# A change to a kernel

A Trainium2 kernel in Tile for eight cores. Each change is traced through the code before it is run; then its result is given, and at the end why.

## The inputs

From the reference program:

~~~python
kernel_name = 'mk_macaron_d1_jaxref_r4_af0282'
~~~

The reference program's inputs, by name, type and shape, before any split over the cores:

~~~text
L0_attn_X: bfloat16 [4, 512, 512]
L0_attn_ln_w: bfloat16 [512]
L0_attn_ln_b: bfloat16 [512]
L0_attn_W_in: bfloat16 [512, 1536]
L0_attn_W_out: bfloat16 [512, 512]
L0_ffn_gate_w: bfloat16 [512, 64]
L0_ffn_bias: bfloat16 [64]
L0_ffn_w_gate: bfloat16 [64, 512, 192]
L0_ffn_w_up: bfloat16 [64, 512, 192]
L0_ffn_w_down: bfloat16 [64, 192, 512]
L0_ffn_ws_gate: bfloat16 [512, 192]
L0_ffn_ws_up: bfloat16 [512, 192]
L0_ffn_ws_down: bfloat16 [192, 512]
~~~

## The kernel

This version passes the check below.

~~~python
import numpy as np
import concourse.bass as bass
from concourse import mybir
from concourse.kernels.custom_comms.operand import DstId, remote_transfer
from concourse.libnrt import (
    TRN2_NUM_CORES_PER_NODE,
    PhysicalAddress,
    get_dma_mask_from_physical,
    logical_to_physical_core_id,
)
A = mybir.AluOpType
AF = mybir.ActivationFunctionType
AX = mybir.AxisListType
BF = mybir.dt.bfloat16
F32 = mybir.dt.float32
F16 = mybir.dt.float16
I32 = mybir.dt.int32
U32 = mybir.dt.uint32
ALL = [list(range(8))]
M8 = ("core_a", "core_b", "hbm")
def input_shard_spec():
    return {
        "L0_attn_X": (("core_a", "core_b"), "hbm", None),
        "L0_ffn_w_gate": (M8, None, None),
        "L0_ffn_w_up": (M8, None, None),
        "L0_ffn_w_down": (M8, None, None),
    }
def _consts():
    p = np.arange(128)
    ident = np.eye(128)
    upper = (p[:, None] < p[None, :]).astype(np.float64)
    ones = np.ones((128, 128))
    i = np.arange(16)
    tok = (1 + 2 * p[:, None, None] + (256 * (i // 2) + i % 2)[None, :, None] + np.zeros((1, 1, 8))).reshape(128, 128)
    S = np.zeros((128, 8, 8, 12))
    for hi in range(12):
        for e in range(8):
            for lo in range(8):
                S[hi * 8 + e, lo, lo, hi] = 1
    S = S.reshape(128, 768)
    diag = np.zeros((128, 8))
    for hi in range(12):
        for e in range(8):
            diag[hi * 8 + e, e] = 1
    return np.concatenate([ident, upper, ones, tok, S, diag], 1).astype(np.float16)
def _rope():
    inv = 1.0 / 10000.0 ** (np.arange(0, 16, 2) / 16.0)
    ang = np.arange(512)[:, None] * inv[None, :]
    cos = np.repeat(np.cos(ang), 2, axis=1)
    sin = np.stack([-np.sin(ang), np.sin(ang)], axis=-1).reshape(512, 16)
    tab = np.concatenate([cos, sin], 1)
    return np.concatenate([tab, tab / np.sqrt(32.0)], 0).astype(np.float32)
def _partners():
    plans = []
    for slot in range(2):
        phys = [logical_to_physical_core_id(lg, slot, trn_type="TRN2") for lg in range(TRN2_NUM_CORES_PER_NODE)]
        plans.append({phys[lg]: phys[lg ^ 1] for lg in range(TRN2_NUM_CORES_PER_NODE)})
    assert plans[0] == plans[1]
    for a, b in plans[0].items():
        assert a // 8 == b // 8 and get_dma_mask_from_physical(a, b) == 0xFFFF
    return plans[0]
def _pair_swap(tc, dst, src, stream):
    partner = _partners()
    with tc.collective(replica_groups=ALL, shared_outs=[dst], sems=2, stream=stream) as cc:
        passed = cc.remote_sem_update_broadcast(cc.sems[1]).ins
        for arm in tc.SwitchCoreId([mybir.EngineType.Pool], n=TRN2_NUM_CORES_PER_NODE):
            pa = PhysicalAddress.from_phys(partner[arm.pa.phys])
            cc.remote_dma_fused([remote_transfer(dst_ids=[DstId(rid=pa.rid, pnc=pa.pnc)], dma_engine_mask=0xFFFF,
                                                 remote_sem=cc.sems[0].sem, src=src, dst=dst)])
        cc.wait_inc(cc.sems[0], 16, acquire=[dst])
        cc.wait_inc(cc.sems[1], passed.remote_sem_inc(), acquire=[dst])
def _to_first(tc, cc, sems, dst, src):
    for arm in tc.SwitchCoreId([mybir.EngineType.Pool], n=2 * TRN2_NUM_CORES_PER_NODE):
        r = arm.logical % 8
        chip = [logical_to_physical_core_id(arm.logical - r + k, arm.node_id_4, trn_type="TRN2") for k in range(8)]
        assert chip[r] == arm.pa.phys
        masks = [get_dma_mask_from_physical(p, chip[0]) for p in chip]
        for sem, d, x in zip(sems, dst, src):
            if r:
                pa = PhysicalAddress.from_phys(chip[0])
                cc.remote_dma_fused([remote_transfer(dst_ids=[DstId(rid=pa.rid, pnc=pa.pnc)], dma_engine_mask=masks[r],
                                                     remote_sem=sem.sem, src=x, dst=d[:, r])])
            else:
                cc.wait_inc(sem, sum(bin(m).count("1") for m in masks[1:]), acquire=[d])
def kernel(tc, ins, outs):
    nc = tc.nc
    X = ins["L0_attn_X"].rearrange("b s d -> (b s) d")
    out = outs[0].rearrange("b s d -> (b s) d")
    pid = nc.partition_id()
    cst_d = nc.inline_tensor(_consts(), name="cst_tab")
    identb_d = nc.inline_tensor(np.eye(128).astype(mybir.dt.np(BF)), name="identb_tab")
    rope_d = nc.inline_tensor(_rope(), name="rope_tab")
    with (
        tc.manual_schedule(engines={mybir.EngineType.SP, mybir.EngineType.Pool, mybir.EngineType.DVE}),
        tc.sbuf_pool(name="w", bufs=1) as wp,
        tc.sbuf_pool(name="act", bufs=1) as ap,
        tc.sbuf_pool(name="work", bufs=2) as wk,
        tc.tile_pool(name="dram", bufs=1, space=bass.MemoryType.DRAM) as dp,
    ):
        x0b = ap.tile([128, 2, 512], BF, name="x0b")
        xv = X.rearrange("(p t) d -> p t d", t=2)
        identb = wp.tile([128, 128], BF, name="identb")
        nc.sync.dma_start(out=x0b[:, 0], in_=xv[:, 0])
        nc.scalar.dma_start(out=x0b[:, 1], in_=xv[:, 1])
        nc.sync.dma_start(out=identb[:], in_=identb_d[:, :])
        cst = wp.tile([128, 4 * 128 + 768 + 8], F16, name="cst")
        nc.scalar.dma_start(out=cst[:], in_=cst_d[:, :])
        ident = cst[:, 0:128]
        upper = cst[:, 128:256]
        ones = cst[:, 256:384]
        tokc = cst[:, 384:512]
        Ssel = cst[0:96, 512:1280].rearrange("p (l s) -> p l s", l=8)
        diag = cst[0:96, 1280:1288]
        gw = wp.tile([128, 4, 64], BF, name="gw")
        nc.sync.dma_start(out=gw[:], in_=ins["L0_ffn_gate_w"].rearrange("(p c) e -> p c e", c=4))
        biasb = wp.tile([128, 64], BF, name="biasb")
        nc.sync.dma_start(out=biasb[:], in_=ins["L0_ffn_bias"][:].unsqueeze(0).broadcast_to([128, 64]))
        wsg = wp.tile([128, 4, 192], BF, name="wsg")
        wsu = wp.tile([128, 4, 192], BF, name="wsu")
        wsd = wp.tile([96, 2, 512], BF, name="wsd")
        nc.sync.dma_start(out=wsg[:], in_=ins["L0_ffn_ws_gate"].rearrange("(p c) f -> p c f", c=4))
        nc.sync.dma_start(out=wsu[:], in_=ins["L0_ffn_ws_up"].rearrange("(p c) f -> p c f", c=4))
        nc.sync.dma_start(out=wsd[:], in_=ins["L0_ffn_ws_down"].rearrange("(p c) d -> p c d", c=2))
        lnwb = wp.tile([128, 2, 4], BF, name="lnwb")
        nc.sync.dma_start(out=lnwb[:, 0], in_=ins["L0_attn_ln_w"].rearrange("(p c) -> p c", c=4))
        nc.sync.dma_start(out=lnwb[:, 1], in_=ins["L0_attn_ln_b"].rearrange("(p c) -> p c", c=4))
        wg = [wp.tile([128, 4, 192], BF, name=f"wg{e}") for e in range(8)]
        wu = [wp.tile([128, 4, 192], BF, name=f"wu{e}") for e in range(8)]
        wd = [wp.tile([128, 2, 512], BF, name=f"wd{e}") for e in range(8)]
        wgv = ins["L0_ffn_w_gate"].rearrange("e (p c) f -> e p c f", c=4)
        wuv = ins["L0_ffn_w_up"].rearrange("e (p c) f -> e p c f", c=4)
        wdv = ins["L0_ffn_w_down"].rearrange("e (p c) d -> e p c d", c=2)
        zt = wp.tile([128, 512], F16, name="zt")
        nc.gpsimd.memset(zt[:], 0.0)
        ybuf = {f: dp.tile([2240, 512], F16, name=f"y{f}") for f in "12"}
        paced = []
        def load(out, in_, pace=5, after=None):
            d = nc.sync.dma_start(out=out, in_=in_)
            if after is not None:
                tc.add_manual_dep(d.ins, after.ins.name, mybir.DependencyInfo(mybir.DependencyClass.Sync, mybir.DependencyReason.DATA), reason="hold back")
            if pace:
                if len(paced) >= pace:
                    tc.add_manual_dep(d.ins, paced[-pace], mybir.DependencyInfo(mybir.DependencyClass.Sync, mybir.DependencyReason.DATA), reason="pace")
                paced.append(d.ins.name)
        def load_expert(e, after=None):
            pace = 5 if e else 0
            load(wg[e][:], wgv[e], pace, after)
            load(wu[e][:], wuv[e], pace)
            load(wd[e][0:96], wdv[e], pace)
        def zero(f, h):
            y = ybuf[f]
            load(y[256 * h:256 * h + 256].rearrange("(p q) d -> p q d", q=2), zt[:].unsqueeze(1).broadcast_to([128, 2, 512]), 4)
            if h == 7:
                load(y[2048:2240].rearrange("(p q) d -> p q d", q=2), zt[0:96].unsqueeze(1).broadcast_to([96, 2, 512]), 4)
        load_expert(0)
        win = wp.tile([128, 4, 1536], BF, name="win")
        wout = wp.tile([128, 4, 512], BF, name="wout")
        ropeK = wp.tile([128, 2, 32], F32, name="ropeK")
        Qm = wp.tile([128, 4, 4, 256], F16, name="Qm")
        hz = [wp.tile([128, 2, 96], F16, name=f"hz{k}") for k in range(3)]
        ropeQ = wp.tile([128, 2, 32], F32, name="ropeQ")
        def load_win(k, after):
            load(win[:, :, k * 512:(k + 1) * 512], ins["L0_attn_W_in"].rearrange("(p c) f -> p c f", c=4)[:, :, k * 512:(k + 1) * 512], after=after)
        def load_attn(after):
            load(ropeK[:], rope_d[bass.ds((pid % 2) * 256, 256), :].rearrange("(p t) f -> p t f", t=2))
            load(ropeQ[:], rope_d[bass.ds((pid % 2) * 256 + 512, 256), :].rearrange("(p t) f -> p t f", t=2))
            load_win(0, after)
            load_win(2, None)
            wv = ins["L0_attn_W_out"].rearrange("(c p) d -> p c d", p=128)
            for h in range(2):
                load(wout[:, 2 * h:2 * h + 2], wv[:, 2 * h:2 * h + 2])
        iotaHi = wp.tile([128, 1, 12, 8], F16, name="iotaHi")
        iotaLo = wp.tile([128, 8, 128], F16, name="iotaLo")
        dumi = wp.tile([96, 8], F32, name="dumi")
        mhalf = wp.tile([128, 4], F32, name="mhalf")
        nc.vector.memset(mhalf[:], -0.5)
        bias = wp.tile([128, 1, 64], F32, name="bias")
        bmin = wp.tile([128, 1], F32, name="bmin")
        lnw = wp.tile([128, 2, 4], F32, name="lnw")
        fins = ap.tile([128, 2, 8, 512], BF, name="fins")
        wgu = [fins[:, 0, e].rearrange("p (c k) -> p c k", c=4) for e in range(8)]
        def reload(e):
            load(wd[e][:, 0], ins["L0_ffn_w_down"][e, 0:128])
            load(wd[e][:, 1], ins["L0_ffn_w_down"][e, 64:192])
            load(wgu[e][:, :, 64:128], wgv[e, :, :, 128:192])
            load(wgu[e][:, :, 0:64], wuv[e, :, :, 128:192])
        dum = wp.tile([1, 4], F32, name="dum")
        nc.vector.memset(dum[:], 0.0)
        def table(func, dep=None):
            nc.scalar.activation(dum[0:1, 1:2], dum[0:1, 0:1] if dep is None else dep, func, scale=0.0)
        table(AF.Silu)
        v3 = lambda a: a.rearrange("p (g e) -> p g e", e=8)
        class Front:
            def __init__(f, tag):
                f.tag = tag
                f.raw = tag == "1"
                if f.raw:
                    f.lgs = wk.tile([128, 2, 64], F32, name="lgs", tag="lgs")
                    f.csum = wk.tile([128, 64], F32, name="csum", tag="csum")
                f.xh = ap.tile([128, 2, 512], F16, name="xh" + tag, tag="xh")
                f.th = wk.tile([128, 2, 64], F32, name="th", tag="th")
                f.st = wk.tile([128, 2, 6], F32, name="st" + tag, tag="st")
                f.mv = ap.tile([128, 2, 2], F32, name="mv" + tag, tag="mv")
                f.ve = ap.tile([128, 2], F32, name="ve" + tag, tag="ve")
                f.rs = ap.tile([128, 2], F32, name="rs" + tag, tag="rs")
                f.xT = ap.tile([128, 4, 256], F16, name="xT" + tag, tag="xT")
                f.sb = wk.tile([128, 2, 64], F32, name="sb", tag="sb")
                f.g8 = wk.tile([128, 16, 8], F32, name="g8", tag="g8")
                f.gs = wk.tile([128, 2, 8], F32, name="gs", tag="gs")
                f.gm8 = wk.tile([128, 2, 8], F32, name="gm8", tag="gm8")
                f.tmp = wk.tile([128, 2, 64], F32, name="tmp", tag="tmp")
                f.t8 = wk.tile([128, 2, 8], F32, name="t8", tag="t8")
                f.mk = wk.tile([128, 8, 2, 8], F16, name="mk", tag="mk")
                f.mki = None
            def raw_logits(f):
                xr = ap.tile([128, 4, 256], BF, name="xr")
                with tc.psum_pool(name="psR", bufs=2) as ps:
                    for t in range(2):
                        pt = ps.tile([128, 4, 128], BF, name="ptr", tag="ptr")
                        for c in range(4):
                            nc.tensor.transpose(pt[:, c], x0b[:, t, c::4], identb[:])
                        nc.scalar.copy(xr[:, :, t * 128:(t + 1) * 128], pt[:])
                    lg = ps.tile([128, 2, 64], F32, name="lg", tag="lg", bufs=1)
                    cs = ps.tile([128, 64], F32, name="cs", tag="cs", bufs=1)
                    for c in range(4):
                        nc.tensor.matmul(cs[:], lhsT=ones, rhs=gw[:, c], start=(c == 0), stop=(c == 3))
                    nc.scalar.activation(f.csum[:], cs[:], AF.Copy, scale=-0.5)
                    for t in range(2):
                        for c in range(4):
                            nc.tensor.matmul(lg[:, t], lhsT=xr[:, c, t * 128:(t + 1) * 128], rhs=gw[:, c], start=(c == 0), stop=(c == 3))
                    nc.scalar.activation(f.lgs[:], lg[:], AF.Copy, scale=0.5)
            def stats(f, x, t):
                nc.vector.bn_stats(f.st[:, t], x)
                nc.vector.bn_aggr(f.mv[:, t], f.st[:, t])
                nc.vector.tensor_scalar(f.ve[:, t:t + 1], f.mv[:, t, 1:2], 1e-5, None, op0=A.add)
                nc.gpsimd.tensor_tensor(f.rs[:, t:t + 1], in0=f.ve[:, t:t + 1], in1=mhalf[:, 0:1], op=A.pow)
            def raw_tanh(f, t):
                nc.vector.scalar_tensor_tensor(f.lgs[:, t], in0=f.csum[:], scalar=f.mv[:, t, 0:1], in1=f.lgs[:, t], op0=A.mult, op1=A.add)
                nc.scalar.activation(f.th[:, t], f.lgs[:, t], AF.Tanh, scale=f.rs[:, t:t + 1])
            def rows(f, x, t):
                nc.vector.tensor_scalar(f.xh[:, t], x, f.mv[:, t, 0:1], f.rs[:, t:t + 1], op0=A.subtract, op1=A.mult)
            def xpose(f, ps, t, tag):
                pt = ps.tile([128, 4, 128], F16, name="pt", tag=tag)
                for c in range(4):
                    nc.tensor.transpose(pt[:, c], f.xh[:, t, c::4], ident)
                nc.scalar.copy(f.xT[:, :, t * 128:(t + 1) * 128], pt[:])
            def logits(f, lg, t):
                for c in range(4):
                    nc.tensor.matmul(lg, lhsT=f.xT[:, c, t * 128:(t + 1) * 128], rhs=gw[:, c], start=(c == 0), stop=(c == 3))
            def gate1(f, t):
                nc.vector.scalar_tensor_tensor(f.sb[:, t], in0=f.th[:, t], scalar=0.5, in1=bias[:, 0], op0=A.mult, op1=A.add)
                for g in range(8):
                    nc.vector.max(f.g8[:, 8 * t + g], f.sb[:, t, 8 * g:8 * g + 8])
            def gate2(f, ts):
                for t in ts:
                    nc.vector.tensor_tensor(f.gs[:, t], in0=f.g8[:, 8 * t:8 * t + 8, 0], in1=f.g8[:, 8 * t:8 * t + 8, 1], op=A.add)
                for t in ts:
                    nc.vector.max(f.gm8[:, t], f.gs[:, t])
                for t in ts:
                    nc.vector.scalar_tensor_tensor(v3(f.tmp[:, t]), in0=f.gs[:, t].unsqueeze(2).broadcast_to([128, 8, 8]), scalar=f.gm8[:, t, 3:4],
                                                   in1=v3(f.sb[:, t]), op0=A.is_ge, op1=A.mult)
                for t in ts:
                    nc.vector.max(f.t8[:, t], f.tmp[:, t])
                for t in ts:
                    f.mki = nc.vector.tensor_scalar(f.mk[:, :, t], v3(f.tmp[:, t]), f.t8[:, t, 5:6], None, op0=A.is_ge)
        def front1():
            f = Front("1")
            f.raw_logits()
            for t in range(2):
                f.stats(x0b[:, t], t)
            for t in range(2):
                f.raw_tanh(t)
            for t in range(2):
                f.rows(x0b[:, t], t)
            nc.vector.tensor_reduce(bmin[:], biasb[:], axis=AX.X, op=A.min)
            nc.vector.tensor_scalar(bias[:, 0], biasb[:], bmin[:, 0:1], 1.5, op0=A.subtract, op1=A.add)
            nc.vector.tensor_copy(lnw[:], lnwb[:])
            nc.gpsimd.iota(iotaHi[:], pattern=[[0, 1], [1, 12], [0, 8]], base=0, channel_multiplier=0, allow_small_or_imprecise_dtypes=True)
            nc.gpsimd.iota(iotaLo[:], pattern=[[1, 8], [0, 128]], base=0, channel_multiplier=0, allow_small_or_imprecise_dtypes=True)
            nc.gpsimd.iota(dumi[:], pattern=[[0, 4], [96, 2]], base=2049, channel_multiplier=1, allow_small_or_imprecise_dtypes=True)
            with tc.psum_pool(name="psA", bufs=2) as ps:
                for t in range(2):
                    f.xpose(ps, t, "pt")
            for t in range(2):
                f.gate1(t)
            f.gate2(range(2))
            return f
        def ffn(x, tag, f, hook=lambda ps, x, t: None):
            with tc.psum_pool(name="psG" + tag, bufs=1) as psG:
                return ffn_(x, tag, f, psG, hook)
        def ffn_(x, tag, f, psG, hook):
            raw = f.raw
            xh, xT, th, tmp, t8, mk, mki = f.xh, f.xT, f.th, f.tmp, f.t8, f.mk, f.mki
            xg = dp.tile([2048, 512], F16, name="xg" + tag)
            rcm = ap.tile([128, 8, 2, 8], F16, name="rcm" + tag, tag="rcm")
            rcw = ap.tile([128, 8, 2, 8], F16, name="rcw" + tag, tag="rcw")
            hs = ap.tile([96, 2, 256], F16, name="hs" + tag, tag="hs")
            if True:
                sg_ = wk.tile([128, 2, 64], F32, name="s", tag="s")
                wm = wk.tile([128, 2, 64], F32, name="wm", tag="wm")
                ws = wk.tile([128, 2], F32, name="wsum", tag="wsum")
                wr = wk.tile([128, 2], F32, name="wr", tag="wr")
                ww_ = wk.tile([128, 8, 2, 8], F16, name="wsnd", tag="wsnd")
                xgt = [xg[:].rearrange("(R p t) d -> t R p d", p=128, t=2)[t] for t in range(2)]
                with tc.collective(replica_groups=ALL, shared_outs=[*xgt, rcm[:], rcw[:]], sems=4, stream="xg") as cc:
                    got = []
                    def rows(t):
                        inc = cc.remote_dma_broadcast_einops(xgt[t], xh[:, t], remote_sem=cc.sems[t], repeat="R p f -> S R p f")
                        got.append((cc.sems[t], inc, xgt[t]))
                    def route(k, dst, src):
                        inc = cc.remote_dma_broadcast_einops(
                            dst[:].rearrange("p R t e -> p R (t e)"), src[:].rearrange("p S t e -> p S (t e)"),
                            remote_sem=cc.sems[k], rearrange="R p S f -> S p R f")
                        got.append((cc.sems[k], inc, dst[:]))
                    rows(0)
                    nc.gpsimd.tensor_scalar(sg_[:], th[:], 0.5, 0.5, op0=A.mult, op1=A.add)
                    for t in range(2):
                        nc.vector.scalar_tensor_tensor(wm[:, t], in0=tmp[:, t], scalar=t8[:, t, 5:6], in1=sg_[:, t], op0=A.is_ge, op1=A.mult, accum_out=ws[:, t:t + 1])
                    nc.vector.reciprocal(wr[:], ws[:])
                    for t in range(2):
                        nc.vector.tensor_scalar(ww_[:, :, t], v3(wm[:, t]), wr[:, t:t + 1], 1.25, op0=A.mult, op1=A.mult)
                    route(2, rcm, mk)
                    rows(1)
                    route(3, rcw, ww_)
                    for sem, inc, dst in got:
                        cc.wait_inc(sem, inc, acquire=[dst])
                if raw:
                    load_expert(1, mki)
                    for h in range(8):
                        zero("1", h)
                    for e in range(2, 8):
                        load_expert(e)
                sgs = wk.tile([96, 2, 256], F16, name="sgs", tag="sgs")
                psgs = []
                for c2 in range(2):
                    psg = psG.tile([96, 2, 256], F32, name="psg", tag=f"py{c2}")
                    for gi, w in enumerate((wsg, wsu)):
                        for c in range(4):
                            nc.tensor.matmul(psg[:, gi], lhsT=w[:, c, c2::2], rhs=xT[:, c], start=(c == 0), stop=(c == 3))
                    nc.scalar.activation(sgs[:, c2], psg[:, 0], AF.Silu)
                    psgs.append(psg)
            Mi = rcm[:].rearrange("p R t e -> p (R t) e")
            M0 = rcm[:, :, 0]
            idx = ap.tile([96, 8], I32, name="idx" + tag, tag="idx")
            sidx = ap.tile([96, 8], I32, name="sidx" + tag, tag="sidx")
            wsl = ap.tile([96, 8], F32, name="wsl" + tag, tag="wsl")
            y = ybuf[tag]
            yr = ap.tile([128, 2, 8, 512], F16, name="yr" + tag, tag="yr0")
            x1 = ap.tile([128, 2, 512], F32 if raw else BF, name="x1" + tag)
            with (tc.psum_pool(name="psE" + tag, bufs=2) as ps,
                  tc.manual_schedule(engines={mybir.EngineType.PE})):
                def junk(n, lhsT, rhs):
                    jt = ps.tile([128, 512], F32, name="junk", tag="po")
                    for _ in range(n):
                        nc.tensor.matmul(jt[0:lhsT.shape[1]], lhsT=lhsT, rhs=rhs, start=True, stop=True)
                Ms = wk.tile([128, 8, 1, 8], F16, name="Ms", tag="Ms")
                nc.vector.tensor_tensor(Ms[:, :, 0], in0=M0, in1=rcm[:, :, 1], op=A.add)
                pos = ps.tile([128, 8, 2, 8], F32, name="pos", tag="gu")
                nc.tensor.matmul(pos[:], lhsT=upper, rhs=Ms[:].broadcast_to([128, 8, 2, 8]), start=True, stop=False, skip_group_check=True)
                nc.tensor.matmul(pos[:, :, 1], lhsT=ident, rhs=M0, start=False, stop=False, skip_group_check=True)
                for j in range(7):
                    nc.tensor.matmul(pos[:, j + 1:8], lhsT=ones, rhs=Ms[:, j:j + 1].broadcast_to([128, 7 - j, 2, 8]),
                                     start=False, stop=(j == 6), skip_group_check=True)
                junk(5, ident, cst[:, 0:512])
                mt = wk.tile([128, 1, 128], F16, name="mt", tag="mt")
                nc.vector.tensor_tensor(mt[:, 0].rearrange("p (i e) -> p i e", e=8), in0=Mi, in1=tokc.rearrange("p (i e) -> p i e", e=8), op=A.mult)
                ww = rcw[:].rearrange("p R t e -> p (R t e)").unsqueeze(1)
                posf = pos[:].rearrange("p R t e -> p (R t e)")
                hi16 = wk.tile([128, 1, 128], mybir.dt.int16, name="hi16", tag="hi16")
                nc.vector.tensor_scalar(hi16[:, 0], posf, -3.5, 0.125, op0=A.add, op1=A.mult)
                lo16 = wk.tile([128, 1, 128], F16, name="lo16", tag="lo16")
                hv = hi16[:, 0].rearrange("p (i o e) -> p i o e", o=1, e=8)
                Am, Bm, Bv, Bw = ([wk.tile(sh, F16, name=f"{nm}{h}", tag=f"{nm}{h}", bufs=1) for h in range(2)]
                                  for nm, sh in (("Am", [128, 8, 12, 8]), ("Bm", [128, 8, 64]), ("Bv", [128, 8, 64]), ("Bw", [128, 8, 64])))
                nc.vector.scalar_tensor_tensor(lo16[:, 0], in0=hi16[:, 0], scalar=-8.0, in1=posf, op0=A.mult, op1=A.add)
                def cols(h):
                    return slice(64 * h, 64 * h + 64)
                for h in range(2):
                    if h == 0:
                        nc.vector.tensor_tensor(Am[h][:], in0=hv[:, 0:8].broadcast_to([128, 8, 12, 8]), in1=iotaHi[:].broadcast_to([128, 8, 12, 8]), op=A.is_equal)
                    nc.vector.tensor_tensor(Bm[h][:], in0=lo16[:, :, cols(h)].broadcast_to([128, 8, 64]), in1=iotaLo[:, :, cols(h)], op=A.is_equal)
                    nc.vector.tensor_tensor(Bv[h][:], in0=Bm[h][:], in1=mt[:, :, cols(h)].broadcast_to([128, 8, 64]), op=A.mult)
                nc.vector.tensor_tensor(Am[1][:], in0=hv[:, 8:16].broadcast_to([128, 8, 12, 8]), in1=iotaHi[:].broadcast_to([128, 8, 12, 8]), op=A.is_equal)
                for h in range(2):
                    nc.vector.tensor_tensor(Bw[h][:], in0=Bm[h][:], in1=ww[:, :, cols(h)].broadcast_to([128, 8, 64]), op=A.mult)
                for c2 in range(2):
                    nc.vector.scalar_tensor_tensor(hs[:, c2], in0=psgs[c2][:, 1], scalar=0.5, in1=sgs[:, c2], op0=A.mult, op1=A.mult)
                def slots1(B):
                    D = ps.tile([96, 8, 8], F32, name="D", tag="gu")
                    for i in range(16):
                        if i == 8 and B is Bv:
                            junk(2, ident, cst[:, 0:512])
                        nc.tensor.matmul(D[:], lhsT=Am[i // 8][:, i % 8].rearrange("p h e -> p (h e)"), rhs=B[i // 8][:, :, (i % 8) * 8:(i % 8) * 8 + 8], start=(i == 0), stop=(i == 15))
                    Dm = wk.tile([96, 8, 8], F16, name="Dm", tag="Dm")
                    nc.vector.tensor_tensor(Dm[:], in0=D[:], in1=diag.unsqueeze(1).broadcast_to([96, 8, 8]), op=A.mult)
                    return Dm
                def slots2(Dm):
                    ST = ps.tile([96, 8], F32, name="ST", tag="pte")
                    for l in range(8):
                        nc.tensor.matmul(ST[:], lhsT=Ssel[:, l], rhs=Dm[:, l, :], start=(l == 0), stop=(l == 7))
                    return ST
                Dv = slots1(Bv)
                Dw = slots1(Bw)
                ST = slots2(Dv)
                nc.vector.tensor_scalar(idx[:], ST[:], -1.0, 0.0, op0=A.add, op1=A.max)
                ST16 = wk.tile([96, 8], F16, name="ST16", tag="ST16")
                nc.vector.tensor_copy(ST16[:], ST[:])
                STw = slots2(Dw)
                nc.vector.tensor_copy(wsl[:], STw[:])
                dup = wk.tile([96, 7, 96], F16, name="dup", tag="dup", bufs=1)
                for e0, e1 in ((0, 4), (4, 7)):
                    R = ps.tile([96, e1 - e0, 96], F32, name="R", tag="po")
                    for e in range(e0, e1):
                        nc.tensor.matmul(R[:, e - e0], lhsT=ST16[:, e + 1:e + 2].broadcast_to([96, 96]), rhs=ident[0:96, 0:96], start=True, stop=True)
                    nc.vector.tensor_tensor(dup[:, e0:e1], in0=R[:], in1=ST16[:, e0:e1].unsqueeze(2).broadcast_to([96, e1 - e0, 96]), op=A.is_equal)
                nd = wk.tile([96, 8], F32, name="nd", tag="nd")
                nc.vector.memset(nd[:, 7:8], 0.0)
                nc.vector.tensor_reduce(nd[:, 0:7], dup[:], axis=AX.X, op=A.add)
                emp = wk.tile([96, 8], F32, name="emp", tag="emp")
                nc.vector.scalar_tensor_tensor(nd[:], in0=nd[:], scalar=0.0, in1=ST16[:], op0=A.is_equal, op1=A.mult)
                nc.vector.scalar_tensor_tensor(emp[:], in0=nd[:], scalar=0.0, in1=dumi[:], op0=A.is_equal, op1=A.mult)
                nc.vector.scalar_tensor_tensor(sidx[:], in0=nd[:], scalar=-1.0, in1=emp[:], op0=A.add, op1=A.add)
                ges = []
                for e in range(8):
                    ge = wk.tile([96, 512], F16, name="ge", tag="ge", bufs=8)
                    nc.gpsimd.indirect_dma_start(ge[:], None, xg[:], bass.IndirectOffsetOnAxis(ap=idx[:, e:e + 1].bitcast(U32), axis=0))
                    ges.append(ge)
                xes, hTs, oes, scat = {}, {}, {}, []
                def trans(e):
                    pt = ps.tile([128, 4, 96], F16, name="pte", tag="pte")
                    for c in range(4):
                        nc.tensor.transpose(pt[:, c], ges[e][:, c::4], ident[0:96, 0:96])
                    xes[e] = wk.tile([128, 4, 96], F16, name="xe", tag="xe", bufs=3)
                    nc.vector.tensor_copy(xes[e][:], pt[:])
                def up(e):
                    g, u = wg[e], wu[e]
                    if raw:
                        lhs = g[:, :, 0::2], g[:, :, 1::2], u[:, :, 0::2], u[:, :, 1::2]
                    else:
                        lhs = g[:, :, 0:128], wgu[e], u[:, :, 0:128]
                    m = lhs[0].shape[2]
                    gu = ps.tile([m, len(lhs), 96], F32, name="gu", tag="gu")
                    for k, l in enumerate(lhs):
                        for c in range(4):
                            nc.tensor.matmul(gu[:, k], lhsT=l[:, c], rhs=xes[e][:, c], start=(c == 0), stop=(c == 3))
                    sg = wk.tile([m, 2, 96], F16, name="sg", tag="sg", bufs=3)
                    h = hTs[e] = hz[e % 3][0:m]
                    nc.scalar.activation(sg[:], gu[:, 0:2], AF.Silu)
                    if raw:
                        nc.vector.tensor_tensor(h[:], in0=gu[:, 2:4], in1=sg[:], op=A.mult)
                    else:
                        nc.vector.tensor_tensor(h[:, 0], in0=gu[:, 2], in1=sg[:, 0], op=A.mult)
                        nc.vector.tensor_tensor(h[64:128, 1], in0=gu[0:64, 1], in1=sg[64:128, 1], op=A.mult)
                def back(e):
                    po = ps.tile([96, 512], F32, name="po", tag="po")
                    m = 96 if raw else 128
                    for c2 in range(2):
                        nc.tensor.matmul(po[:], lhsT=hTs[e][:, c2], rhs=wd[e][0:m, c2], start=(c2 == 0), stop=(c2 == 1))
                    oe = wk.tile([96, 512], F16, name="oe", tag="oe", bufs=4)
                    if e == 0:
                        nc.scalar.activation(oe[:], po[:], AF.Copy, scale=wsl[:, e:e + 1])
                    else:
                        ow = wk.tile([96, 512], F16, name="ow", tag="ow")
                        nc.scalar.activation(ow[:], po[:], AF.Copy, scale=wsl[:, e:e + 1])
                        pm = ps.tile([96, 512], F32, name="pm", tag="po")
                        nc.tensor.matmul(pm[:], lhsT=dup[:, e - 1], rhs=oes[e - 1][:], start=True, stop=True)
                        nc.vector.tensor_tensor(oe[:], in0=pm[:], in1=ow[:], op=A.add)
                    oes[e] = oe
                    d = nc.gpsimd.indirect_dma_start(y[:], bass.IndirectOffsetOnAxis(ap=sidx[:, e:e + 1].bitcast(U32), axis=0), oe[:], None, compute_op=A.add)
                    if e >= 1:
                        tc.declare_no_dep(d.ins, scat[-1], reason="neighbouring experts write distinct rows")
                    if e >= 2:
                        tc.add_manual_dep(d.ins, scat[-2], mybir.DependencyInfo(mybir.DependencyClass.Sync, mybir.DependencyReason.DATA), reason="same rows")
                    scat.append(d.ins.name)
                    if raw and e == 3:
                        load_win(1, d)
                    if raw and e == 7:
                        load_attn(d)
                pieces = [(t, c0, 256) for t in range(2) for c0 in (0, 256)]
                pys = []
                def shared(pool, tag):
                    t, c0, n = pieces[len(pys)]
                    py = pool.tile([128, n], F32, name="py", tag=tag)
                    for c2 in range(2):
                        nc.tensor.matmul(py[:], lhsT=hs[:, c2, t * 128:(t + 1) * 128], rhs=wsd[:, c2, c0:c0 + n], start=(c2 == 0), stop=False)
                    pys.append(py)
                shared(psG, "py0")
                shared(psG, "py1")
                junk(7, ident, cst[:, 0:512])
                trans(0)
                trans(1)
                up(0)
                for e in range(8):
                    if e + 2 < 8:
                        trans(e + 2)
                    if e + 1 < 8:
                        up(e + 1)
                    back(e)
                if raw:
                    m = nc.vector.memset(Qm[:], 0.0)
                    tc.add_manual_dep(m.ins, scat[-1], mybir.DependencyInfo(mybir.DependencyClass.Sync, mybir.DependencyReason.DATA), reason="hold back")
                    nc.vector.memset(fins[:, 1], 0.0)
                    for h in hz:
                        nc.vector.memset(h[0:64, 1], 0.0)
                junk(20 if raw else 12, oes[7][:, 0:128], oes[7][:])
                shared(ps, "gu")
                shared(ps, "gu")
                def total():
                    for (t, c0, n), py in zip(pieces, pys):
                        c = slice(c0, c0 + n)
                        for R in range(8):
                            nc.tensor.matmul(py[:], lhsT=ident, rhs=yr[:, t, R, c], start=False, stop=(R == 7))
                        nc.vector.tensor_tensor(x1[:, t, c], in0=py[:], in1=x[:, t, c], op=A.add)
                        if c0 + n == 512:
                            hook(ps, x1, t)
                last = [(0, 0, 512), (1, 0, 256), (1, 256, 512)]
                fin = [] if raw else [fins[:, t, :, a:b] for t, a, b in last]
                with tc.collective(replica_groups=ALL, shared_outs=[yr[:], *fin], sems=4 + len(fin), stream="y") as cc:
                    sends = []
                    for k, (t, c0, n) in enumerate(pieces):
                        src = y[0:2048].rearrange("(S p t) d -> t p S d", p=128, t=2)[t][:, :, c0:c0 + n]
                        dst = yr[:, t, :, c0:c0 + n]
                        inc = cc.remote_dma_broadcast_einops(dst, src, remote_sem=cc.sems[k], rearrange="R p S f -> S p R f")
                        sends.append((cc.sems[k], inc, dst))
                    for sem, inc, dst in sends:
                        cc.wait_inc(sem, inc, acquire=[dst])
                    if not raw:
                        total()
                        _to_first(tc, cc, cc.sems[4:], fin, [x1[:, t, a:b] for t, a, b in last])
                if raw:
                    total()
            return x1, yr[:, 1, 7]
        class Norm:
            def __init__(n):
                n.st = ap.tile([128, 2, 6], F32, name="sta")
                n.mv = ap.tile([128, 2, 2], F32, name="mva")
                n.vv = ap.tile([128, 2, 2], F32, name="vva")
                n.r2 = ap.tile([128, 2, 2], F32, name="r2a")
                n.z2 = ap.tile([128, 2, 512], F16, name="z2")
                n.xaT = ap.tile([128, 2, 4, 128], F16, name="xaT")
            def hook(n, ps, x, t):
                if t == 1:
                    n.trans(ps, "gu", 0, ())
                n.norm(x, t)
            def trans(n, ps, tag, t, dve):
                pt = ps.tile([128, 4, 128], F16, name="pt", tag=tag)
                for c in range(4):
                    nc.tensor.transpose(pt[:, c], n.z2[:, t, c::4], ident)
                for c in range(4):
                    if c in dve:
                        nc.vector.tensor_scalar(n.xaT[:, t, c], pt[:, c], lnw[:, 0, c:c + 1], lnw[:, 1, c:c + 1], op0=A.mult, op1=A.add)
                    else:
                        nc.scalar.activation(n.xaT[:, t, c], pt[:, c], AF.Identity, scale=lnw[:, 0, c:c + 1], bias=lnw[:, 1, c:c + 1])
            def norm(n, x, t):
                if t == 0:
                    table(AF.Exp, x[0:1, 0, 0:1])
                nc.vector.bn_stats(n.st[:, t], x[:, t])
                nc.vector.bn_aggr(n.mv[:, t], n.st[:, t])
                nc.vector.tensor_scalar(n.vv[:, t, 0:1], n.mv[:, t, 1:2], 1.0 + 1e-5, 1e-10, op0=A.mult, op1=A.add)
                nc.vector.tensor_scalar(n.vv[:, t, 1:2], n.mv[:, t, 1:2], 1e-5, None, op0=A.add)
                nc.gpsimd.tensor_tensor(n.r2[:, t], in0=n.vv[:, t], in1=mhalf[:, 0:2], op=A.pow)
                nc.vector.tensor_scalar(n.z2[:, t], x[:, t], n.mv[:, t, 0:1], n.r2[:, t, 0:1], op0=A.subtract, op1=A.mult)
        def attn(x, n):
            return attn_(x, n, ap)
        def attn_(x, n, tp):
            mv, r2, z2 = n.mv, n.r2, n.z2
            xz = tp.tile([128, 512], F32, name="xz")
            xzp = tp.tile([128, 2, 2, 512], BF, name="xzp")
            xaT = n.xaT
            KT = tp.tile([128, 2, 4, 256], F16, name="KT")
            V = tp.tile([128, 2, 2, 16, 33], F16, name="V")
            nc.gpsimd.memset(V[:, 0, :, :, 32:33], 1.0)
            ctx = tp.tile([128, 2, 16, 32], F16, name="ctx")
            nmx = tp.tile([128, 32], F32, name="nmx")
            x2 = ap.tile([128, 2, 512], F32, name="x2")
            units = [(ch, qt, j) for qt in range(2) for ch in range(4) for j in range(4)]
            with tc.psum_pool(name="psF", bufs=2) as ps, tc.manual_schedule(engines={mybir.EngineType.PE}):
                ab = tp.tile([128, 2, 2], F32, name="ab")
                for t in range(2):
                    nc.gpsimd.tensor_scalar(ab[:, t, 0:1], r2[:, t, 1:2], 1.0, None, op0=A.add)
                    nc.gpsimd.tensor_scalar(ab[:, t, 1:2], r2[:, t, 1:2], mv[:, t, 0:1], -1.0, op0=A.mult, op1=A.mult)
                    nc.gpsimd.tensor_scalar(xz[:], x[:, t], ab[:, t, 0:1], ab[:, t, 1:2], op0=A.mult, op1=A.add)
                    nc.gpsimd.tensor_copy(xzp[:, t, 0], xz[:])
                    nc.gpsimd.tensor_tensor(xzp[:, t, 1], in0=xz[:], in1=xzp[:, t, 0], op=A.subtract)
                def big(name):
                    return ps.tile([128, 512], F32, name=name, tag="big", bufs=3)
                def proj(lh, k, name):
                    pq = big(name)
                    for c in range(4):
                        nc.tensor.matmul(pq[:], lhsT=lh[:, c], rhs=win[:, c, k * 512:(k + 1) * 512], start=(c == 0), stop=(c == 3))
                    return pq
                def rope1(src, tab, scale=1.0):
                    q16 = wk.tile([128, 16, 32], F16, name="q16", tag="q16", bufs=3)
                    sv = src[:].rearrange("p (h d) -> p h d", d=32)
                    ta = wk.tile([128, 16, 16], F32, name="ta", tag="ta")
                    tb = wk.tile([128, 16, 16], F32, name="tb", tag="tb")
                    nc.vector.tensor_tensor(ta[:], in0=sv[:, :, 0:16], in1=tab[:, 0:16].unsqueeze(1).broadcast_to([128, 16, 16]), op=A.mult)
                    for k in range(2):
                        nc.vector.tensor_tensor(tb[:, :, k::2], in0=sv[:, :, 1 - k:16:2], in1=tab[:, 16 + k:32:2].unsqueeze(1).broadcast_to([128, 16, 8]), op=A.mult)
                    nc.scalar.activation(q16[:, :, 16:32], sv[:, :, 16:32], AF.Copy, scale=scale)
                    nc.vector.tensor_tensor(q16[:, :, 0:16], in0=ta[:], in1=tb[:], op=A.add)
                    return q16
                def rope2(q16, t, isq):
                    pt = ps.tile([128, 4, 128], F16, name="ptq", tag="st")
                    for c in range(4):
                        nc.tensor.transpose(pt[:, c], q16[:, 4 * c:4 * c + 4].rearrange("p h d -> p (h d)"), ident)
                    if isq:
                        for j in range(4):
                            r = slice(32 * j, 32 * j + 32)
                            if t:
                                nc.scalar.copy(Qm[r, :, j, t * 128:(t + 1) * 128], pt[r])
                            else:
                                nc.vector.tensor_copy(Qm[r, :, j, t * 128:(t + 1) * 128], pt[r])
                    else:
                        nc.scalar.copy(KT[:, 0, :, t * 128:(t + 1) * 128], pt[:])
                def val(t):
                    pv = proj(xaT[:, t], 2, "pv")
                    nc.scalar.copy(V[:, 0, t, :, 0:32], pv[:].rearrange("p (h d) -> p h d", d=32))
                Ps, PTs, dgs, pvs = {}, {}, {}, {}
                def stage_s(u):
                    ch, qt, j = units[u]
                    sm = big("sm")
                    nc.tensor.matmul(sm[:], lhsT=Qm[:, ch, j, qt * 128:(qt + 1) * 128], rhs=KT[:, :, ch], start=True, stop=True)
                    nc.vector.reduce_max(nmx[:, u:u + 1], sm[:], axis=AX.X, negate=True)
                    if u % 2 or u >= 28:
                        Ps[u] = wk.tile([128, 4, 128], F16, name="P", tag="P", bufs=3)
                        nc.scalar.activation(Ps[u][:].rearrange("p a b -> p (a b)"), sm[:], AF.Exp, bias=nmx[:, u:u + 1])
                    else:
                        dgs[u] = wk.tile([128, 1, 128], F16, name="dg", tag="dg", bufs=4)
                        nc.gpsimd.tensor_scalar(dgs[u][:, 0], ident, nmx[:, u:u + 1], None, op0=A.mult)
                def stage_t(u, dve=False):
                    ch, qt, j = units[u]
                    PTs[u] = wk.tile([128, 4, 128], F16, name="PT", tag="PT", bufs=5)
                    if u % 2 or u >= 28:
                        pt = ps.tile([128, 4, 128], F16, name="pT", tag="st")
                        for kt in range(4):
                            nc.tensor.transpose(pt[:, kt], Ps[u][:, kt], ident)
                        if dve:
                            nc.vector.tensor_copy(PTs[u][:], pt[:])
                        else:
                            nc.scalar.copy(PTs[u][:], pt[:])
                        return
                    sT = ps.tile([128, 4, 128], F32, name="sT", tag="st")
                    for kt in range(4):
                        nc.tensor.matmul(sT[:, kt], lhsT=KT[:, kt // 2, ch, (kt % 2) * 128:(kt % 2) * 128 + 128], rhs=Qm[:, ch, j, qt * 128:(qt + 1) * 128],
                                         start=(kt == 0), stop=False, skip_group_check=True)
                    nc.tensor.matmul(sT[:], lhsT=ones, rhs=dgs[u][:].broadcast_to([128, 4, 128]), start=False, stop=True, skip_group_check=True)
                    nc.scalar.activation(PTs[u][:], sT[:], AF.Exp)
                def stage_v(u):
                    ch, qt, j = units[u]
                    if j == 0:
                        pvs[0] = ps.tile([128, 4, 33], F32, name="pvo", tag="pvo", bufs=2)
                    pv = pvs[0]
                    for kt in range(4):
                        nc.tensor.matmul(pv[:, j], lhsT=PTs[u][:, kt], rhs=V[:, kt // 2, kt % 2, 4 * ch + j], start=(kt == 0), stop=(kt == 3))
                    if j == 3:
                        rc = wk.tile([128, 4], F32, name="rc", tag="rc")
                        nc.vector.reciprocal(rc[:], pv[:, :, 32])
                        nc.vector.tensor_tensor(ctx[:, qt, 4 * ch:4 * ch + 4], in0=pv[:, :, 0:32], in1=rc[:].unsqueeze(2).broadcast_to([128, 4, 32]), op=A.mult)
                poos = {}
                def outproj(t, c):
                    if c == 0:
                        poos[t] = ps.tile([128, 512], F32, name="poo", tag="poo", bufs=1)
                        for k in range(2):
                            nc.tensor.matmul(poos[t][:], lhsT=identb[:], rhs=xzp[:, t, k], start=(k == 0), stop=False)
                    pt = ps.tile([128, 128], F16, name="ptc", tag="st")
                    nc.tensor.transpose(pt[:], ctx[:, t, 4 * c:4 * c + 4].rearrange("p h d -> p (h d)"), ident)
                    cT = wk.tile([128, 128], F16, name="cT", tag="cT")
                    nc.vector.tensor_copy(cT[:], pt[:])
                    return cT
                def outproj_b(t, c, cT):
                    nc.tensor.matmul(poos[t][:], lhsT=cT[:], rhs=wout[:, c], start=False, stop=(c == 3))
                def qk(t, k):
                    q = k == 0
                    return rope1(proj(xaT[:, t], k, "pq"), (ropeQ if q else ropeK)[:, t], float(1.0 / np.sqrt(32.0)) if q else 1.0)
                fl = lambda a: a.rearrange("p c k -> p (c k)")
                fv = lambda a: a.rearrange("p t h d -> p (t h d)")
                k0 = qk(0, 1)
                pq = proj(xaT[:, 0], 0, "pq")
                n.trans(ps, "st", 1, (0, 1, 2, 3))
                q0 = rope1(pq, ropeQ[:, 0], float(1.0 / np.sqrt(32.0)))
                k1 = qk(1, 1)
                rope2(k0, 0, False)
                val(0)
                q1 = qk(1, 0)
                rope2(k1, 1, False)
                _pair_swap(tc, fl(KT[:, 1]), fl(KT[:, 0]), "pk")
                rope2(q0, 0, True)
                val(1)
                _pair_swap(tc, fv(V[:, 1]), fv(V[:, 0]), "pv")
                rope2(q1, 1, True)
                f = Front("2")
                def fill(n):
                    jt = big("junk")
                    for _ in range(n):
                        nc.tensor.matmul(jt[:], lhsT=ident, rhs=KT[:, :, 0], start=True, stop=True)
                cT = {}
                starts = {10: (0, 0), 14: (0, 1), 18: (0, 2), 22: (0, 3), 28: (1, 0), 30: (1, 1)}
                for i in range(32):
                    stage_s(i)
                    if i == 4:
                        nc.vector.tensor_scalar(zt[0:1, 0:1], V[0:1, 1, 1, 15, 0:1], 0.0, None, op0=A.mult)
                        for h in range(8):
                            zero("2", h)
                        for e in range(8):
                            reload(e)
                    if i >= 3:
                            stage_t(i - 3, i >= 30)
                    if i >= 5:
                        stage_v(i - 5)
                    if i in starts:
                        cT[i] = outproj(*starts[i])
                    if i - 1 in starts:
                        outproj_b(*starts[i - 1], cT[i - 1])
                    if i == 24:
                        f.stats(poos[0][:], 0)
                        nc.scalar.copy(x2[:, 0], poos[0][:])
                    if i == 26:
                        f.rows(poos[0][:], 0)
                    if i == 29:
                        f.xpose(ps, 0, "st")
                stage_v(27)
                stage_t(29, True)
                stage_t(30, True)
                stage_v(28)
                stage_t(31, True)
                table(AF.Silu, Ps[31][0:1, 0, 0:1])
                stage_v(29)
                c2 = outproj(1, 2)
                stage_v(30)
                stage_v(31)
                outproj_b(1, 2, c2)
                lg = big("lg")
                f.logits(lg[:, 0:64], 0)
                tc.keep_in_program_order(nc.scalar.activation(f.th[:, 0], lg[:, 0:64], AF.Tanh, scale=0.5))
                fill(1)
                c3 = outproj(1, 3)
                fill(1)
                outproj_b(1, 3, c3)
                f.stats(poos[1][:], 1)
                nc.scalar.copy(x2[:, 1], poos[1][:])
                f.gate1(0)
                f.rows(poos[1][:], 1)
                fill(8)
                f.xpose(ps, 1, "st")
                f.gate2([0])
                fill(2)
                lg = big("lg")
                f.logits(lg[:, 0:64], 1)
                nc.scalar.activation(f.th[:, 1], lg[:, 0:64], AF.Tanh, scale=0.5)
                f.gate1(1)
                f.gate2([1])
            return x2, f
        n = Norm()
        x1, yrlast = ffn(x0b, "1", front1(), n.hook)
        x2, front2 = attn(x1, n)
        x3, _ = ffn(x2, "2", front2)
        if True:
            ov = out.rearrange("(R p t) d -> p R t d", p=128, t=2)
            with tc.If(pid == 0):
                for k, (t, a, b) in enumerate([(0, 0, 512), (1, 0, 256), (1, 256, 512)]):
                    eng = nc.sync if k % 2 else nc.scalar
                    eng.dma_start(out=ov[:, 0, t, a:b], in_=x3[:, t, a:b])
                    eng.dma_start(out=ov[:, 1:8, t, a:b], in_=fins[:, t, 1:8, a:b])
~~~

## The check

Each version is built for the chip and then run in the instruction-level simulator with its race detector on. The run must end, and the outputs must be finite and agree with the reference within bounds. A version can fail by a data race, a semaphore race, a deadlock, NaN or inf, wrong values, a read of memory that it has not written, or a refusal by the build. The simulator fills memory that was never written with NaN and refuses most reads of bytes that still belong to an earlier tile. Tile gives a tile its slot at its first write; tiles of one tag take their slots in the order in which the code first writes them, while other ready work may be reordered; a deadlock over slots is found when the kernel is built.

## Change 1, to the kernel above

~~~diff
--- before.py
+++ after.py
@@ -69,7 +69,7 @@
                                                  remote_sem=cc.sems[0].sem, src=src, dst=dst)])
         cc.wait_inc(cc.sems[0], 16, acquire=[dst])
         cc.wait_inc(cc.sems[1], passed.remote_sem_inc(), acquire=[dst])
-def _to_first(tc, cc, sems, dst, src):
+def _to_first(tc, cc, done, sems, dst, src):
     for arm in tc.SwitchCoreId([mybir.EngineType.Pool], n=2 * TRN2_NUM_CORES_PER_NODE):
         r = arm.logical % 8
         chip = [logical_to_physical_core_id(arm.logical - r + k, arm.node_id_4, trn_type="TRN2") for k in range(8)]
@@ -79,9 +79,11 @@
             if r:
                 pa = PhysicalAddress.from_phys(chip[0])
                 cc.remote_dma_fused([remote_transfer(dst_ids=[DstId(rid=pa.rid, pnc=pa.pnc)], dma_engine_mask=masks[r],
-                                                     remote_sem=sem.sem, src=x, dst=d[:, r])])
+                                                     remote_sem=sem.sem, src=x, dst=d[:, r])], local_sem=done)
             else:
                 cc.wait_inc(sem, sum(bin(m).count("1") for m in masks[1:]), acquire=[d])
+        if r:
+            cc.wait_inc(done, len(src) * bin(masks[r]).count("1"), acquire_for_writing=src, block_collective=True)
 def kernel(tc, ins, outs):
     nc = tc.nc
     X = ins["L0_attn_X"].rearrange("b s d -> (b s) d")
@@ -515,7 +517,7 @@
                             hook(ps, x1, t)
                 last = [(0, 0, 512), (1, 0, 256), (1, 256, 512)]
                 fin = [] if raw else [fins[:, t, :, a:b] for t, a, b in last]
-                with tc.collective(replica_groups=ALL, shared_outs=[yr[:], *fin], sems=4 + len(fin), stream="y") as cc:
+                with tc.collective(replica_groups=ALL, shared_outs=[yr[:], *fin], sems=5 + len(fin), stream="y") as cc:
                     sends = []
                     for k, (t, c0, n) in enumerate(pieces):
                         src = y[0:2048].rearrange("(S p t) d -> t p S d", p=128, t=2)[t][:, :, c0:c0 + n]
@@ -526,7 +528,7 @@
                         cc.wait_inc(sem, inc, acquire=[dst])
                     if not raw:
                         total()
-                        _to_first(tc, cc, cc.sems[4:], fin, [x1[:, t, a:b] for t, a, b in last])
+                        _to_first(tc, cc, cc.sems[4], cc.sems[5:], fin, [x1[:, t, a:b] for t, a, b in last])
                 if raw:
                     total()
             return x1, yr[:, 1, 7]
~~~

### Trace

1. Hunks in order.
   - `_to_first` gains the parameter `done`.
   - Each sender's `remote_dma_fused` gains `local_sem=done`. After the three-transfer loop, an arm with `r` nonzero gains `cc.wait_inc(done, len(src) * bin(masks[r]).count("1"), acquire_for_writing=src, block_collective=True)`.
   - The "y" collective asks for `5 + len(fin)` semaphores: 5 in layer 1 and 8 in layer 2.
   - The call passes `cc.sems[4]` as `done` and `cc.sems[5:]` as the landing semaphores. No tile, pool tag, bank or shape changes.

2. Semaphore indices. In layer 2, `fin` has three slices, so `sems=8` gives indices 0..7. The piece sends take `cc.sems[k]` for k = 0..3, `done` takes 4, and `cc.sems[5:]` is 5, 6, 7. `zip(sems, dst, src)` pairs three with three with three, so no transfer is dropped and none shares a landing semaphore with a piece. In layer 1, `fin` is empty, indices 0..3 are used, and index 4 is neither incremented nor waited on. An idle semaphore leaves no wait to starve. Whether the builder objects to one is not in the printed lines.

3. Names. `masks`, `r` and `src` are bound in the arm before the new line, and `if r:` stands after the `for sem, d, x` loop, inside the arm loop. `src` is the caller's list of three `x1` slices, so `len(src)` is 3. `acquire` elsewhere takes a list of access patterns, and `acquire_for_writing` gets the same kind of list.

4. Is `done` the right kind of object? The file has two forms: `remote_transfer(... remote_sem=sem.sem ...)` takes the inner handle, while methods of `cc` take the wrapper, as in `remote_dma_broadcast_einops(..., remote_sem=cc.sems[k])` and `cc.wait_inc(cc.sems[0], ...)`. `local_sem` is an argument of `cc.remote_dma_fused`, a method of `cc`, so the wrapper fits that pattern. The signature is not printed, so some doubt stays.

5. Does the count come out? Core 0 waits on each landing semaphore for `sum(bin(m).count("1") for m in masks[1:])`, which is one increment per selected engine per sender. `_pair_swap` agrees: mask 0xFFFF, wait 16. The Trainium skill, on why a DMA counts 16, says each participating engine posts a +1 after its own data. If the local side follows the mask likewise, an 8-engine mask gives 3 × 8 = 24 and a 16-engine mask 48, exactly the wait. If the local side always added 16 per transfer, a smaller mask would still reach the number but early. No printed line settles which holds. The two readings agree for full masks.

6. Can three transfers sharing `done` make a semaphore race? The skill warns that two DMAs in flight on one semaphore can satisfy a partial wait with each other's increments. First trip: the x1 t=0 transfer is issued. Middle: the t=1 left half. Last: the t=1 right half. No wait on `done` falls between them. The only wait asks for the total of all three, so under the per-engine count no subset of increments meets it. Core 0 never posts to `done` on another core, since it is local, and nothing clears it within the collective.

7. Can the new wait hang? On core 3, say, Pool issues three transfers, then waits. Local completion needs the DMA's reads of `x1` and its progress into core 0's `fins`; it needs no Pool instruction after the wait. Core 0's arm waits on 5, 6, 7 for seven senders, and each sender issues all three before its own wait, so nothing core 0 needs sits behind a blocked wait. Core 0 itself skips the line through `if r:`. `block_collective=True` holds Pool on a sender, and no collective follows layer 2. There is no cycle.

8. Data order. `x1` is written by `total()` before `_to_first` is traced, and the sends read it as before. After the collective, `x3` is read by the output DMAs under `tc.If(pid == 0)`, a read beside a read. `fins` remains acquired on core 0 by the unchanged `cc.wait_inc(sem, ..., acquire=[d])`. The added wait only orders later writers of `x1`, of which there are none. Values and coverage are unchanged.

9. Weighing. Every traced path closes. The riskiest addition is the shared `done` count, closed by the single wait for `len(src) * bin(masks[r]).count("1")` after all three issues. The remaining risk is the unseen convention of `local_sem`: a refusal at build, or a count it does not reach. The forecast is a pass.

Verdict before the run: it passes the check (chance of passing: 70 in 100).

### Result

The version passed the check.

## Why change 1 passed

A near version failed with a semaphore race:

~~~text
concourse.bass_interp.WorkerRaceCondition: Worker process crashed during simulation: 2 (exit code 1), 3 (exit code 1), 4 (exit code 1), 5 (exit code 1), 6 (exit code 1)
Worker 2 raised bass_rust.SemaphoreRace: Pool (I-6329) clears semaphore 106:collective_5_88 from 80 to 0 but is not ordered after these increments of it, which may then land after it:
Pool (I-2717) (incremented it to 48)
Pool (I-2718) (incremented it to 64)
Pool (I-2719) (incremented it to 80)
(The other workers' errors are in this exception's `raised`, and on stderr.)
~~~

From that version to this one:

~~~diff
--- before.py
+++ after.py
@@ -83,4 +83,6 @@
             else:
                 cc.wait_inc(sem, sum(bin(m).count("1") for m in masks[1:]), acquire=[d])
+        if r:
+            cc.wait_inc(done, len(src) * bin(masks[r]).count("1"), acquire_for_writing=src, block_collective=True)
 def kernel(tc, ins, outs):
     nc = tc.nc
~~~

The riskiest place is the end of `done`'s life. `local_sem=done` gives each sender three increments that land whenever its DMAs progress, and Pool later clears that semaphore. Something must order the clear after them.

The line that does so is `cc.wait_inc(done, len(src) * bin(masks[r]).count("1"), acquire_for_writing=src, block_collective=True)`. By the tools' settled facts, it announces the count and, with `block_collective=True`, runs as a Pool wait. Announced counts are also waited for at kernel end, and the join pads arms such as core 0's that announce less.

The near version differs only by this line and its `if r:`. Its sends still raised `done`, but nothing announced the gain. Worker 2's message shows the result: Pool I-6329 "clears semaphore 106:collective_5_88 from 80 to 0" unordered after I-2717, I-2718 and I-2719, which brought it to 48, 64 and 80. Those are three steps of 16, 48 in all, starting from 32 (likely an earlier use of the slot). The count 3 × 16 agrees with the wait if that worker's mask has 16 bits.

The deciding rule, that a clear must be ordered after every earlier increment, comes from the message.

On a chip. No chip run of this version is shown, and a pass in the simulator leaves that open.

The trace in hindsight. Step 6 came nearest: it asked about a semaphore race and matched the wait to the total of all three sends, but it looked only at partial waits and stopped at "nothing clears it within the collective". The clear that follows was never examined.

Step 8 is false: "The added wait only orders later writers of `x1`, of which there are none." It also orders the semaphore's clear after the three increments of 16 on worker 2, and without it the near version fails.

Step 7 is also wrong that core 0's arm waits on 5, 6 and 7. Those `cc.wait_inc` calls lack `block_collective=True`, so they only announce counts and hold no engine; core 0's later accesses to `fins` wait for them. The absence of a cycle still holds.

Steps 4 and 5 rested on the unseen convention of `local_sem`. The pass settles that the wrapper is accepted and the count is met; 16 per send is shown for worker 2 only, so a smaller mask's behaviour is not shown. Step 2's doubt about an idle semaphore is settled: the build accepts it.

To carry over. When a send gains a local completion semaphore, check that a wait announces its whole count, so that the later clear is ordered after every increment, even if no later write needs the source buffer.
